# A change to a kernel

A Trainium2 kernel in raw Bass. Each change is traced through the code before it is run; then its result is given, and at the end why.

## The inputs

From the reference program:

~~~python
kernel_name = 'mk_decoder_preln_d2_seqx_r4_66f58d'
~~~

The reference program's inputs, by name, type and shape:

~~~text
x: float32 [8, 512, 256]
ctx_1024: float32 [8, 512, 256]
mask_BxS2_bf1: bool [8, 512]
L0_attn_q_w: float32 [256, 256]
L0_attn_q_b: float32 [256]
L0_attn_k_w: float32 [256, 256]
L0_attn_k_b: float32 [256]
L0_attn_v_w: float32 [256, 256]
L0_attn_v_b: float32 [256]
L0_attn_pk_w: float32 [256, 256]
L0_attn_pk_b: float32 [256]
L0_attn_pv_w: float32 [256, 256]
L0_attn_pv_b: float32 [256]
L0_xattn_W_q: float32 [256, 256]
L0_xattn_W_kv: float32 [256, 512]
L0_xattn_W_c: float32 [256, 256]
L0_ffn_w_gate: float32 [1024, 256]
L0_ffn_w_up: float32 [1024, 256]
L0_ffn_w_down: float32 [256, 1024]
L1_attn_W_qkv: float32 [256, 3072]
L1_attn_W_out: float32 [1024, 256]
L1_xattn_Wq: float32 [256, 256]
L1_xattn_bq: float32 [256]
L1_xattn_Wk: float32 [256, 256]
L1_xattn_bk: float32 [256]
L1_xattn_Wv: float32 [256, 256]
L1_xattn_bv: float32 [256]
L1_xattn_Wo: float32 [256, 256]
L1_xattn_bo: float32 [256]
L1_ffn_router_W: float32 [256, 8]
L1_ffn_router_b: float32 [8]
L1_ffn_W1: float32 [8, 256, 1024]
L1_ffn_b1: float32 [8, 1024]
L1_ffn_W2: float32 [8, 1024, 256]
L1_ffn_b2: float32 [8, 256]
~~~

## The kernel

This version passes the check below. Parts that the changes do not touch are left out, as marked.

~~~python
from contextlib import ExitStack
import numpy as np
import concourse.bass as bass
from concourse import mybir
F32 = mybir.dt.float32
BF16 = mybir.dt.bfloat16
F32R = mybir.dt.float32r
I32 = mybir.dt.int32
U32 = mybir.dt.uint32
U8 = mybir.dt.uint8
ALU = mybir.AluOpType
ACT = mybir.ActivationFunctionType
AX = mybir.AxisListType
P = 128
B, T, C = 8, 512, 256
NT = T // P
KC = C // P
NX = B * NT
H = 16
EPS = 1e-5
MASKED = -1e9
NEG = -1e30
class Loop:
    def __init__(self, sem, per, before=0):
        self.sem, self.per, self.before = sem, per, before
# ... lines 26 to 36 left out
class Space:
    def __init__(self, nc, ctx, name):
        self.nc, self.ctx, self.name, self.sems = nc, ctx, name, []
    def sb(self, name, shape, dt=F32):
        return self.ctx.enter_context(self.nc.sbuf_tensor(f"{self.name}_{name}", shape, dt))
    def ps(self, name, shape, dt=F32):
        return self.ctx.enter_context(self.nc.psum_tensor(f"{self.name}_{name}", shape, dt))
# ... lines 44 to 91 left out
def spread_attention(nc, name, x_mem, consts, wq_d, wk_d, wv_d, wo_d, ctx_d, rope, mask_d):
    D, R, PAIRS, GROUPS = 16, 2, H // 2, H // 4
# ... lines 94 to 97 left out
    NQK = 4
# ... lines 99 to 102 left out
    at = {}
    for b in range(B):
# ... lines 105 to 130 left out
        for m, ts in enumerate(((-14.4, -12.8), (1.6, 3.2))):
            for part, t in enumerate(ts):
                at[("v", b, m, part)] = o + t
        for c, t in enumerate((24.9, 39.2)):
            at[("back", b, c)] = o + t
# ... lines 136 to 150 stand in the diff
    last_part = {"qk": KC - 1, "v": 1, "out": 1}
    def in_order(kinds, when=lambda st: at[st]):
        return sorted((st for st in at if st[0] in kinds), key=when)
    def counted(steps):
        return {st: n + 1 for n, st in enumerate(steps)}
    def finishing(steps):
        return [st for st in steps if st[0] not in last_part or st[3] == last_part[st[0]]]
    RINGED = ("norm", "qk", "rot", "v", "turn", "back", "out", "mt")
    BY_ACT = ("norm", "qk", "v", "back", "value")
    ACT_DMA = [("stack", 0, 0, 3), ("mdma", 0, 0)]
    pe_steps = in_order(RINGED + ("max", "exact", "value"))
# ... lines 162 to 171 left out
    for n, st in enumerate(pe_steps):
        if st[0] in ("max", "exact"):
# ... lines 174 to 182 left out
    for st in pe_steps:
        if st[0] in ("max", "exact"):
            slot[st] = len(seen) % SLOTS
            reused[st] = seen[-SLOTS] if len(seen) >= SLOTS else None
            seen.append(st)
# ... lines 188 to 208 stand in the diff
            pt_slot[st], pt_freed[st] = pt_free.pop(0)
# ... lines 210 to 213 left out
    with ExitStack() as ctx:
        s = Space(nc, ctx, name)
        h_tok = x_mem[:, 0:NT, :]
        hT, cT = s.sb("hT", [P, KC, T]), s.sb("cT", [P, 2, KC, T])
        wq, wk, wv, wo = (s.sb(n, [P, KC, H * D]) for n in ("wq", "wk", "wv", "wo"))
        cos, sin, turnm = s.sb("cos", [P, T]), s.sb("sin", [P, T]), s.sb("turnm", [P, P])
        rows, rsin = s.sb("rows", [P, 2, T]), s.sb("rsin", [P, 2, T])
        parts = s.sb("parts", [P, NQK, 2, T], F32R)
        qs, ks = s.sb("qs", [P, PAIRS, T], F32R), s.sb("ks", [P, PAIRS, T], F32R)
        ones = s.sb("ones", [2, T], F32R)
        nmax = s.sb("nmax", [P, 2, 4, 2 * NT])
# ... lines 225 to 231 left out
        m8, mall, m8r = s.sb("m8", [P, B, T], U8), s.sb("mall", [P, T], BF16), s.sb("m8r", [B, T], U8)
        qmask, kmask = s.sb("qmask", [B, T], F32R), s.sb("kmask", [B, T], F32R)
        S = s.ps("S", [P, SLOTS, R, 512])
        W = s.ps("W", [P, BANKS, 512])
        s_load, s_set, s_pad, s_qmask, s_init = s.sem("load"), s.sem("set"), s.sem("pad"), s.sem("qmask"), s.sem("init")
        s_early, s_ones, s_mask, s_wv, s_stack_act, s_mrow_act = (s.sem(n) for n in ("early", "ones", "mask", "wv_in", "stack_act", "mrow_act"))
        s_wk, s_wq, s_rot, s_m8, s_lows = (s.sem(n) for n in ("wk_in", "wq_in", "rot_in", "m8_in", "lows_in"))
        s_ctx = [s.sem(f"ctx{n}") for n in range(2)]
        s_stack, s_mrow = [s.sem(f"stack{g}") for g in range(GROUPS)], [s.sem(f"mrow{g}") for g in range(GROUPS)]
        s_full, s_act, s_dve = s.sem("full"), s.sem("by_act"), s.sem("by_dve")
        s_guarded, s_maxed, s_scored, s_exped, s_valued = (s.sem(n) for n in ("guarded", "maxed", "scored", "exped", "valued"))
        s_stat, s_root, s_htok, s_high, s_mhi, s_inv = (s.sem(n) for n in ("stat", "root", "htok", "high", "mhi", "inv"))
        s_rope, s_mall = s.sem("rope"), s.sem("mall")
        NDMA, FEWER = 16 * 16, 4 * 16
        ROPE = 4
        def roped(eng, b, n, short=0):
            if (b, n) == (0, 0):
                eng.wait_ge(s_early, ROPE - short)
# ... lines 250 to 270 stand in the diff
                for e in range(2):
                    eng.dma_start(qs[64 * r + QROWS + e:64 * r + QROWS + e + 1, 2 * g:2 * g + 2, :].bitcast(F32),
                                  mrow[32 * e + 8 * r:32 * e + 8 * r + 8, g % 2, :].bitcast(F32)).then_inc(sem, 16)
        def pe_program(pe):
            def free_bank(st):
                before = emptied[st]
                if before:
                    if before[0] in BY_ACT:
                        pe.wait_ge(s_act, nth_act[before])
                    else:
                        pe.wait_ge(s_dve, nth_dve[before])
# ... lines 282 to 290 left out
            for st in pe_steps:
# ... lines 292 to 388 left out
                elif kind == "v":
# ... lines 390 to 396 left out
                                      start=(kc == 0), stop=(kc == KC - 1))
# ... lines 398 to 405 stand in the diff
                if kind == "exact":
# ... lines 407 to 416 left out
                elif kind == "mt":
                    act.wait_ge(s_full, nth_full[st])
                    if nth_mhi[st] > 1:
                        act.wait_ge(s_dve, nth_dve[("mt", b, n - 1) if n else ("mt", b - 1, GROUPS - 1)])
# ... lines 421 to 439 left out
                elif kind == "high":
                    roped(act, b, n, 1)
# ... lines 442 to 444 left out
                    act.copy(parts[:, n, 0, :], rows[:, n % 2, :]).then_inc(s_high, 1)
                elif kind == "v":
                    act.wait_ge(s_full, nth_full[st])
                    if b >= 2:
# ... lines 449 to 456 stand in the diff
                elif kind == "back":
# ... lines 458 to 461 left out
        def dve_program(dve):
            for st in dve_steps:
                kind, b, n = st[:3]
                src = W[:, bank[first_part(st)], :] if first_part(st) in bank else None
                if kind == "max":
# ... lines 467 to 470 left out
                    if b == 0 and n == 0:
                        dve.wait_ge(s_init, 1)
                    dve.wait_ge(s_guarded, nth_max[st])
                    dve.tensor_reduce(nmax[:, g % 2, 0:R, n % PER_G], S[:, slot[st], :, :], AX.X, ALU.max, negate=True).then_inc(s_maxed, 1)
                elif kind == "stat":
# ... lines 476 to 478 left out
                    if n == NT - 1:
# ... lines 480 to 491 stand in the diff
                    dve.wait_ge(s_mhi, nth_mhi[st])
# ... lines 493 to 495 left out
                    dve.scalar_tensor_tensor(out=mrow[:, n % 2, :], in0=mhi[:, :].bitcast(F32), scalar=lows[:, 0:1], in1=src[0:64, 0:P],
                                             op0=ALU.mult, op1=ALU.add).then_inc(s_dve, 1)
                elif kind == "rot":
# ... lines 499 to 504 left out
                    dve.tensor_tensor(rsin[:, n % 2, :], src, sin[:, :], ALU.mult).then_inc(s_dve, 1)
                elif kind == "cosine":
                    dve.wait_ge(s_rot, 48)
                    dve.wait_ge(s_act, nth_act[("qk", b, n, KC - 1)])
                    dve.tensor_tensor(parts[:, n, 1, :].bitcast(F32), rows[:, n % 2, :], cos[:, :], ALU.mult).then_inc(s_early, 1)
                elif kind == "rope":
                    row, low = rows[:, n % 2, :], parts[:, n, 1, :]
# ... lines 512 to 529 left out
                elif kind == "out":
                    dve.wait_ge(s_full, nth_full[st])
                    xt = x_mem[:, NT + b * NT + 2 * n:NT + b * NT + 2 * n + 2, :]
                    dve.tensor_tensor(xt, src.rearrange("p (i c) -> p i c", c=C), xt, ALU.add).then_inc(s_dve, 1)
        def pool_program(pool):
# ... lines 535 to 540 left out
            for st in pool_steps:
                kind, b, n = st[:3]
                if kind == "root":
# ... lines 544 to 548 left out
                    pool.tensor_tensor(rstd[:, :], rstd[:, :], half[:, :], ALU.pow).then_inc(s_root, 1)
                    pool.wait_ge(s_root, 4 * b + 2)
# ... lines 551 to 568 stand in the diff
                            pool.wait_ge(s_early, ROPE)
                        pool.tensor_copy(mall[:, :], m8[:, b, :]).then_inc(s_mall, 1)
                    if n % 2 == 0:
                        pool.wait_ge(s_mall, b + 1)
                        pool.tensor_tensor(row, row, mall[:, :], ALU.mult).then_inc(s_rope, 1)
                    else:
                        pool.sem_inc(s_rope, 1)
                    pool.wait_ge(s_high, nth_high[("high", b, n)])
                    if b:
                        for g in (n // 2 * 2, n // 2 * 2 + 1):
# ... lines 579 to 589 stand in the diff
            sp.wait_ge(s_init, 4)
            for r in range(R):
                sp.dma_start(ks[64 * r + QROWS:64 * r + MROWS, :, :].bitcast(F32),
                             ones[:, :].bitcast(F32).unsqueeze(1).to_broadcast([2, PAIRS, T])).then_inc(s_ones, 16)
                for stack, row in ((qs, qmask), (ks, kmask)):
                    sp.dma_start(stack[64 * r + 3 * D:64 * r + 3 * D + 1, :, :].bitcast(F32),
                                 row[0:1, :].bitcast(F32).unsqueeze(1).to_broadcast([1, PAIRS, T])).then_inc(s_mask, 16)
            for st in sp_steps:
                kind, b, n = st[:3]
                if kind == "ctx":
                    if b == 0:
                        continue
# ... lines 602 to 604 left out
                elif kind == "stack":
# ... lines 606 to 613 stand in the diff
                                     row[b:b + 1, :].bitcast(F32).unsqueeze(1).to_broadcast([1, 2, T])).then_inc(s_stack[g], 16)
                elif kind == "mdma":
                    sp.wait_ge(s_dve, nth_dve[("mt", b, n)])
# ... lines 617 to 634 left out
def window_attention(nc, name, x_mem, consts, wq_d, wk_d, wv_d, wo_d, ctx_d, rope, bias_d):
    D, R, PAIRS, GROUPS = 16, 2, H // 2, H // 4
# ... lines 637 to 641 left out
    NQK = 4
# ... lines 643 to 645 left out
    scale = float(D) ** -0.5
# ... lines 647 to 654 stand in the diff
        for i in range(NT):
            at[("stat", b, i)] = o - 35.4 + i
        at[("root", b, 0)] = o - 31.0
        at[("htok", b, 0)] = o - 29.0
        at[("norm", b, 0)] = o - 25.3
        at[("norm", b, 1)] = o - 23.2
        for n, t in zip(QK_ORDER, (-24.0, -20.0, -16.0, -12.0)):
            for part in range(KC):
                at[("qk", b, n, part)] = o + t + part + 0.5
            at[("rot", b, n)] = o + t + 2.5
# ... lines 665 to 675 left out
        for u in range(UNITS):
            at[("cover_exact", b, u)] = o + u
            at[("cover_max", b, u)] = o + u - LEAD + 0.02
            at[("exact", b, u)] = o + u + 0.04
            at[("max", b, u)] = o + u - LEAD + 0.06
        for m, t in enumerate((-13.0, -9.0)):
            for part in range(2):
                at[("v", b, m, part)] = o + t + 0.4 + 0.3 * part
        for c, t in enumerate((18.7, 26.7)):
            at[("back", b, c)] = o + t
# ... lines 686 to 700 stand in the diff
    last_part = {"qk": KC - 1, "v": 1, "out": 1}
    def in_order(kinds, when=lambda st: at[st]):
        return sorted((st for st in at if st[0] in kinds), key=when)
    def counted(steps):
        return {st: n + 1 for n, st in enumerate(steps)}
    def finishing(steps):
        return [st for st in steps if st[0] not in last_part or st[3] == last_part[st[0]]]
    RINGED = ("norm", "qk", "rot", "v", "turn", "back", "out", "mt", "fix")
    BY_ACT = ("norm", "qk", "v", "back", "value")
    ACT_DMA = [("stack", 0, 0, 3), ("mdma", 0, 0)]
    COVERS = ("cover_max", "cover_exact")
    pe_steps = in_order(RINGED + COVERS + ("max", "exact", "value"))
# ... lines 713 to 722 left out
    for n, st in enumerate(pe_steps):
        if st[0] in COVERS + ("max", "exact"):
# ... lines 725 to 733 left out
    for st in pe_steps:
        if st[0] in COVERS:
# ... lines 736 to 738 left out
            seen.append(st)
# ... lines 740 to 750 stand in the diff
    nth_high = counted([st for st in act_steps if st[0] == "high"])
    nth_mhi = counted([st for st in act_steps if st[0] == "mt"])
    nth_turn = counted([st for st in dve_steps if st[0] == "turn"])
# ... lines 754 to 760 stand in the diff
            pt_slot[st], pt_freed[st] = pt_free.pop(0)
# ... lines 762 to 766 left out
    with ExitStack() as ctx:
        s = Space(nc, ctx, name)
        h_tok = x_mem[:, 0:NT, :]
        hT, cT = s.sb("hT", [P, KC, T]), s.sb("cT", [P, 2, KC, T])
        wq, wk, wv, wo = (s.sb(n, [P, KC, H * D]) for n in ("wq", "wk", "wv", "wo"))
        cos, sin, turnm = s.sb("cos", [P, T]), s.sb("sin", [P, T]), s.sb("turnm", [P, P])
        rows, rsin = s.sb("rows", [P, 2, T]), s.sb("rsin", [P, 2, T])
        parts = s.sb("parts", [P, NQK, 2, T], F32R)
        qs, ks = s.sb("qs", [P, PAIRS, T], F32R), s.sb("ks", [P, PAIRS, T], F32R)
        ones = s.sb("ones", [2, T], F32R)
        nmax = s.sb("nmax", [P, 2, 4, 2 * NT])
        mhi, mrow, lows = s.sb("mhi", [64, P], F32R), s.sb("mrow", [64, 2, P], F32R), s.sb("lows", [64, 1])
        PT = s.sb("PT", [P, PTS, R, T])
        V = s.sb("V", [P, 2, NT, H, 2 * D])
        Oraw, O, OT = s.sb("Oraw", [P, 2, T]), s.sb("O", [P, NT, C]), s.sb("OT", [P, KC, T])
# ... lines 782 to 788 stand in the diff
        S = s.ps("S", [P, SLOTS, R, 512])
        W = s.ps("W", [P, BANKS, 512])
        s_load, s_set, s_pad, s_ones, s_init = s.sem("load"), s.sem("set"), s.sem("pad"), s.sem("ones"), s.sem("init")
        s_early, s_wv, s_stack_act, s_mrow_act = (s.sem(n) for n in ("early", "wv_in", "stack_act", "mrow_act"))
        s_wk, s_wq, s_rot, s_lows, s_bqk, s_bo = (s.sem(n) for n in ("wk_in", "wq_in", "rot_in", "lows_in", "bqk_in", "bo_in"))
        s_band, s_cast, s_bqs, s_wide, s_bias = s.sem("band_in"), s.sem("cast"), s.sem("bqs"), s.sem("wide"), s.sem("bias")
        s_ctx = [s.sem(f"ctx{n}") for n in range(2)]
        s_stack, s_mrow = [s.sem(f"stack{g}") for g in range(GROUPS)], [s.sem(f"mrow{g}") for g in range(GROUPS)]
        s_full, s_act, s_dve = s.sem("full"), s.sem("by_act"), s.sem("by_dve")
        s_guarded, s_maxed, s_scored, s_exped, s_valued = (s.sem(n) for n in ("guarded", "maxed", "scored", "exped", "valued"))
        s_stat, s_root, s_htok, s_high, s_mhi, s_inv = (s.sem(n) for n in ("stat", "root", "htok", "high", "mhi", "inv"))
        s_rope = s.sem("rope")
        NDMA, FEWER = 12 * 16, 0
        ROPE = 3
        def roped(eng, b, n, short=0):
            if (b, n) == (0, 0):
                eng.wait_ge(s_early, ROPE - short)
# ... lines 806 to 826 stand in the diff
                for e in range(2):
                    eng.dma_start(qs[64 * r + QROWS + e:64 * r + QROWS + e + 1, 2 * g:2 * g + 2, :].bitcast(F32),
                                  mrow[32 * e + 8 * r:32 * e + 8 * r + 8, g % 2, :].bitcast(F32)).then_inc(sem, 16)
        def pe_program(pe):
            def free_bank(st):
                before = emptied[st]
                if before:
                    if before[0] in BY_ACT:
                        pe.wait_ge(s_act, nth_act[before])
                    else:
                        pe.wait_ge(s_dve, nth_dve[before])
# ... lines 838 to 846 left out
            for st in pe_steps:
# ... lines 848 to 854 stand in the diff
                        rows_r = slice(HALF * r, HALF * r + HALF)
                        for h in range(2):
                            pe.matmul(dst[HALF * h:HALF * h + HALF, r, :], ident_bf[rows_r, rows_r],
                                      band[rows_r, h, t:t + 2, :].rearrange("p i c -> p (i c)"), start=True, stop=False, skip_group_check=True)
# ... lines 859 to 971 left out
                elif kind == "v":
# ... lines 973 to 980 left out
                    if part == 1:
# ... lines 982 to 989 stand in the diff
                if kind == "exact":
# ... lines 991 to 993 left out
                    else:
                        act.wait_ge(s_cast, 1)
# ... lines 996 to 1002 left out
                elif kind == "mt":
                    act.wait_ge(s_full, nth_full[st])
                    if nth_mhi[st] > 1:
                        act.wait_ge(s_dve, nth_dve[("mt", b, n - 1) if n else ("mt", b - 1, GROUPS - 1)])
                    act.copy(mhi[:, :], src[0:64, 0:P]).then_inc(s_mhi, 1)
                elif kind == "htok":
                    act.wait_ge(s_root, 4 * (b + 1))
                    if b:
                        act.wait_ge(s_full, nth_full[("norm", b - 1, KC - 1)])
                    for i in range(NT):
                        act.activation(h_tok[:, i, :], x_mem[:, NT + b * NT + i, :], ACT.Identity, bias=shift[:, i:i + 1],
                                       scale=rstd[:, i:i + 1]).then_inc(s_htok, 1)
                elif kind == "norm":
# ... lines 1016 to 1019 left out
                elif kind == "qk":
                    act.wait_ge(s_full, nth_full[st])
                    before = ("rope", b, n - 2) if n >= 2 else ("rope", b - 1, n + 2)
# ... lines 1023 to 1029 stand in the diff
                    act.activation(rows[:, n % 2, :], src, ACT.Identity, bias=bqk[:, KC + c:KC + c + 1] if n % 2 else bqs[:, c:c + 1],
                                   scale=1.0 if n % 2 else scale).then_inc(s_act, 1)
                elif kind == "high":
                    roped(act, b, n, 1)
# ... lines 1034 to 1036 left out
                    act.copy(parts[:, n, 0, :], rows[:, n % 2, :]).then_inc(s_high, 1)
                elif kind == "v":
                    act.wait_ge(s_full, nth_full[st])
                    if b >= 2:
# ... lines 1041 to 1048 stand in the diff
                elif kind == "back":
                    act.wait_ge(s_full, nth_full[st])
# ... lines 1051 to 1053 left out
        def dve_program(dve):
            for st in dve_steps:
                kind, b, n = st[:3]
                src = W[:, bank[first_part(st)], :] if first_part(st) in bank else None
                if kind == "max":
# ... lines 1059 to 1062 left out
                    if b == 0 and n == 0:
                        dve.wait_ge(s_init, 1)
                    dve.wait_ge(s_guarded, nth_max[st])
                    p, t = unit(n)
                    n0 = p % 2 * NT + 2 * t
# ... lines 1068 to 1077 stand in the diff
                        dve.wait_ge(s_root, 4 * b)
                    dve.bn_stats(stats[:, n, :], x_mem[:, NT + b * NT + n, :]).then_inc(s_stat, 1)
                    if n == NT - 1:
# ... lines 1081 to 1091 stand in the diff
                    dve.wait_ge(s_mhi, nth_mhi[st])
# ... lines 1093 to 1095 left out
                    dve.scalar_tensor_tensor(out=mrow[:, n % 2, :], in0=mhi[:, :].bitcast(F32), scalar=lows[:, 0:1], in1=src[0:64, 0:P],
                                             op0=ALU.mult, op1=ALU.add).then_inc(s_dve, 1)
                elif kind == "rot":
# ... lines 1099 to 1104 left out
                    dve.tensor_tensor(rsin[:, n % 2, :], src, sin[:, :], ALU.mult).then_inc(s_dve, 1)
# ... lines 1106 to 1109 left out
                elif kind == "rope":
                    row, low = rows[:, n % 2, :], parts[:, n, 1, :]
# ... lines 1112 to 1134 left out
        def pool_program(pool):
# ... lines 1136 to 1141 left out
            for st in pool_steps:
# ... lines 1143 to 1154 left out
                elif kind == "bias":
                    pool.wait_ge(s_htok, NT * (b + 1))
                    pool.wait_ge(s_dve, nth_dve[("fix", 0, 0)])
                    xt = x_mem[:, NT + b * NT:NT + (b + 1) * NT, :]
                    pool.tensor_tensor(xt, xt, bo[:, :].unsqueeze(1).to_broadcast([P, NT, C]), ALU.add).then_inc(s_bias, 1)
                else:
                    row, base = rows[:, n % 2, :], ROPE * (nth_rope[st] - 1)
# ... lines 1162 to 1171 stand in the diff
                        for g in (n // 2 * 2, n // 2 * 2 + 1):
                            stacked(pool, b - 1, g)
                    pool.tensor_tensor(parts[:, n, 1, :], row, parts[:, n, 0, :].bitcast(F32), ALU.subtract).then_inc(s_rope, 1)
# ... lines 1175 to 1190 stand in the diff
                sp.dma_start(ks[HALF * r + QROWS:HALF * r + MROWS, :, :].bitcast(F32),
                             ones[:, :].bitcast(F32).unsqueeze(1).to_broadcast([2, PAIRS, T])).then_inc(s_ones, 16)
            for st in sp_steps:
                kind, b, n = st[:3]
                if kind == "ctx":
                    if b == 0:
                        continue
# ... lines 1198 to 1200 left out
                elif kind == "stack":
# ... lines 1202 to 1209 stand in the diff
        with nc.Block() as block:
# ... lines 1211 to 1226 left out
def self_attention(nc, x_mem, consts, wq_d, wk_d, wv_d, wo_d):
    D = 64
# ... lines 1229 to 1274 left out
    RINGED = ("q", "k", "v", "norm", "mt", "sum", "out")
# ... lines 1276 to 1281 left out
    for kind in ("exact", "max", "av", "sum"):
        counted[kind] = lambda k, kind=kind: k == kind
    class Pass:
        def __init__(self, which, prev=None):
# ... lines 1286 to 1297 left out
    with ExitStack() as ctx:
        s = Space(nc, ctx, "self1")
        h_tok = x_mem[:, 0:NT, :]
        wq, wk, wv = (s.sb(n, [P, KC, H * D], F32R) for n in ("wq", "wk", "wv"))
# ... lines 1302 to 1305 left out
        nmax = s.sb("nmax", [P, NT, P])
        mrow = s.sb("mrow", [P, T], F32R)
        ones_r, ones = s.sb("ones_r", [P, P], F32R), s.sb("ones", [P, D])
# ... lines 1309 to 1319 left out
        s_load, s_set, s_cast, s_low = s.sem("load"), s.sem("set"), s.sem("cast"), s.sem("low")
# ... lines 1321 to 1595 left out
    def __init__(self, s, tensor, banks, steps, drained_by, before=None):
        self.tensor, self.banks, self.steps = tensor, banks, steps
        self.before = before or self
# ... lines 1599 to 1602 left out
        for st, e in zip(steps, self.who):
# ... lines 1604 to 1619 left out
    def wait_full(self, eng, it, st, iterations=0):
        self.full.wait(eng, it, self.place[st] + 1 + iterations * self.full.per)
    def wait_drained(self, eng, it, st, iterations=0):
# ... lines 1623 to 1625 left out
BAND = LOOKBACK + P
# ... lines 1627 to 1653 left out
        bias, shift, phrase = s.sb("bias", [P, 2, BAND]), s.sb("shift", [P, BAND]), s.sb("phrase", [P, BAND])
# ... lines 1655 to 1659 left out
        pair, epair, nmax = s.sb("pair", [P, NT, 2]), s.sb("epair", [P, NT, 2]), s.sb("nmax", [P, NT])
# ... lines 1661 to 1666 left out
        S = s.ps("S", [P, NT, 512])
# ... lines 1668 to 1675 left out
        s_stat = Loop(s.sem("stat"), 2 * NT)
# ... lines 1677 to 1894 left out
INNER = 1024
# ... lines 1896 to 1915 left out
        wq = {n: s.sb("wq_" + n, [P, 2 * INNER], BF16) for n in names}
        part, mean, winv = s.sb("part", [P, 3]), s.sb("mean", [P, 3]), s.sb("winv", [P, 3])
        ones = s.sb("ones", [P, P])
# ... lines 1919 to 1942 left out
        s_stat = Loop(s.sem("stat"), 2 * NT)
# ... lines 1944 to 2201 left out
        later32, later, ones = s.sb("later32", [P, P]), s.sb("later", [P, P], BF16), s.sb("ones", [P, P], BF16)
# ... lines 2203 to 2205 left out
        row = s.sb("row", [P, NX])
# ... lines 2207 to 2375 left out
    s_turned, s_moved, s_first, s_act, s_dve, s_second, s_y = (s.sem(n) for n in ("turned", "moved", "first", "by_act", "by_dve", "second", "y"))
# ... lines 2377 to 2504 left out
def build(nc, a, outs, phases=("band", "cross0", "ffn", "self", "cross1", "moe")):
    with ExitStack() as ctx:
# ... lines 2507 to 2530 left out
        if "band" in phases:
# ... lines 2532 to 2538 left out
            self_attention(nc, x_mem, consts, a["L1_attn_W_q"], a["L1_attn_W_k"], a["L1_attn_W_v"], a["L1_attn_W_out"])
# ... lines 2540 to 2546 stand in the diff
            with nc.Block() as block:
# ... lines 2548 to 2551 left out
def rotation_tables():
    D = C // H
    f = np.float32
    d = np.arange(P) % 32 // 2
# ... lines 2556 to 2570 left out
def spread_order():
    D = C // H
# ... lines 2573 to 2604 left out
def laid_out(inputs):
# ... lines 2606 to 2618 left out
    qkv = a["L1_attn_W_qkv"].reshape(C, -1, 3)
    for n, name in enumerate("qkv"):
        m[f"L1_attn_W_{name}"] = qkv[:, :, n]
    m["L1_attn_W_out"] = a["L1_attn_W_out"]
    for n in "qkvo":
# ... lines 2624 to 2629 stand in the diff
    return {k: np.ascontiguousarray(v) for k, v in m.items()}
# ... lines 2631 to 2642 left out
~~~

## The check

Each version is built for the chip and then run in the instruction-level simulator with its race detector on. The run must end, and the outputs must be finite and agree with the reference within bounds. A version can fail by a data race, a semaphore race, a deadlock, NaN or inf, wrong values, a read of memory that it has not written, or a refusal by the build. The simulator fills memory that was never written with NaN and refuses most reads of bytes that still belong to an earlier tile.

## Change 1, to the kernel above

~~~diff
--- before.py
+++ after.py
@@ -136,15 +136,21 @@
         for m, ts in enumerate(((41.6, 42.0), (43.2, 43.25))):
             for part, t in enumerate(ts):
                 at[("out", b, m, part)] = o + t
-    start = {("htok", 0, 0): -29.2, ("norm", 0, 0): -28.0, ("norm", 0, 1): -27.9,
-             ("rot", 0, 1): -29.0, ("rope", 0, 1): -28.9, ("high", 0, 1): -27.6,
-             ("cosine", 0, 0): -27.3, ("rot", 0, 0): -27.0, ("rope", 0, 0): -26.65, ("high", 0, 0): -26.9,
-             ("rot", 0, 3): -26.4, ("rope", 0, 3): -26.0, ("high", 0, 3): -25.8,
-             ("rot", 0, 2): -25.5, ("rope", 0, 2): -25.4, ("high", 0, 2): -25.0}
-    for n, t in ((1, -30.0), (0, -27.5), (3, -27.2), (2, -26.3)):
+    start = {("root", 0, 0): -31.5, ("htok", 0, 0): -31.1, ("root", 1, 0): -31.0, ("htok", 1, 0): -28.3,
+             ("init", 0, 0): -31.4, ("cosine", 0, 0): -29.65,
+             ("rot", 0, 1): -29.5, ("rope", 0, 1): -29.6, ("high", 0, 1): -29.15,
+             ("rot", 0, 0): -29.4, ("rope", 0, 0): -29.0, ("high", 0, 0): -29.0,
+             ("rot", 0, 3): -28.2, ("rope", 0, 3): -28.0, ("high", 0, 3): -27.8,
+             ("rot", 0, 2): -27.7, ("rope", 0, 2): -27.5, ("high", 0, 2): -26.5, ("mall", 0, 0): -30.95, ("cast", 0, 0): -30.9}
+    for c in range(KC):
+        start[("norm", 0, c)] = -30.9 + 0.1 * c
+    for i in range(NT):
+        start[("stat", 0, i)] = -40.0 + i
+        start[("stat", 1, i)] = -31.2 + 0.05 * i
+    for n, t in ((1, -30.0), (0, -29.8), (3, -28.8), (2, -28.0)):
         for part in range(KC):
             start[("qk", 0, n, part)] = t + 0.1 * part
-    for m, t in enumerate((-29.5, -28.5)):
+    for m, t in enumerate((-29.2, -28.5)):
         for part in range(2):
             start[("v", 0, m, part)] = t + 0.1 * part
     at.update(start)
@@ -188,21 +194,21 @@
     def soon(st, lag):
         return min(at[st] + lag, next_use.get(st, 1e9) - 0.01)
     act_steps = in_order(("exact", "htok", "high", "mt") + BY_ACT)
-    act_steps = sorted(act_steps + ACT_DMA, key=lambda st: -26.5 if st[0] == "stack" else at[st])
+    act_steps = sorted(act_steps + ACT_DMA, key=lambda st: -28.95 if st[0] == "stack" else at[st])
     act_steps = [st for st in act_steps if st in finishing(act_steps) and (st[0] != "value" or st[3] == NT - 1)]
     dve_kinds = ("rot", "turn", "out", "mt")
     dve_steps = finishing(in_order(("max", "stat") + dve_kinds, lambda st: soon(st, 0.3) if st[0] in dve_kinds else at[st]))
-    dve_steps = sorted(dve_steps + [("cosine", 0, 0), ("rope", 0, 0)],
+    dve_steps = sorted(dve_steps + [("cosine", 0, 0), ("rope", 0, 0), ("init", 0, 0), ("cast", 0, 0)],
                        key=lambda st: soon(st, 0.3) if st[0] in dve_kinds else at[st])
     nth_act = counted([st for st in act_steps if st[0] in BY_ACT])
     nth_dve = counted([st for st in dve_steps if st[0] in dve_kinds])
     nth_high = counted([st for st in act_steps if st[0] == "high"])
     nth_mhi = counted([st for st in act_steps if st[0] == "mt"])
     nth_turn = counted([st for st in dve_steps if st[0] == "turn"])
-    pool_steps = in_order(("root", "rope"))
+    pool_steps = in_order(("root", "rope", "mall"))
     pool_steps.remove(("rope", 0, 0))
     nth_rope = counted([st for st in pool_steps if st[0] == "rope"])
-    sp_steps = [st for st in in_order(("ctx", "stack", "mdma")) if st not in ACT_DMA]
+    sp_steps = [st for st in in_order(("ctx", "stack", "mdma")) if st not in ACT_DMA + [("stack", 0, 0, 1)]]
     pt_slot, pt_freed, pt_free = {}, {}, [(n, None) for n in range(PTS)]
     for st in pe_steps:
         if st[0] == "exact":
@@ -250,21 +256,22 @@
             else:
                 eng.wait_ge(s_rope, ROPE * nth_rope[("rope", b, n)] - short)
         def stacked(eng, b, g):
-            eng.wait_ge(s_stack[g], NDMA * (b + 1) - FEWER - (3 * 16 if g == 0 else 0))
+            eng.wait_ge(s_stack[g], NDMA * (b + 1) - FEWER - (4 * 16 if g == 0 else 0))
             if b == 0 and g == 0:
-                eng.wait_ge(s_stack_act, 3 * 16)
+                eng.wait_ge(s_stack_act, 4 * 16)
         def rows_in(eng, b, g):
             if (b, g) == (0, 0):
                 eng.wait_ge(s_mrow_act, 64)
             else:
                 eng.wait_ge(s_mrow[g], 64 * (b + (g > 0)))
-        def stack_dmas(eng, st, sem):
-            g, (which, r) = st[2], ((1, 0), (1, 1), (0, 0), (0, 1))[st[3]]
+        def stack_dmas(eng, g, which, r, parts_of, sem):
             qk = g // 2 * 2 + which
             stack = (qs, ks)[which]
             pair = slice(2 * g, 2 * g + 2)
             from_ = slice(64 * (g % 2) + 32 * r, 64 * (g % 2) + 32 * r + 32)
             for j, e in enumerate((0, 0, 1) if which else (0, 1, 0)):
+                if e not in parts_of:
+                    continue
                 eng.dma_start(stack[64 * r + j * D:64 * r + (j + 1) * D, pair, :].bitcast(F32), parts[from_, qk, e, :].bitcast(F32)).then_inc(sem, 16)
         def maxima_dmas(eng, g, sem):
             for r in range(R):
@@ -398,8 +405,8 @@
                     if part == 1:
                         m.then_inc(s_full, 1)
         def act_program(act):
+            act.dma_start(wq[:, :, :], wq_d.rearrange("(k p) n -> p k n", p=P)).then_inc(s_wq, 16)
             act.dma_start(wv[:, :, :], wv_d.rearrange("(k p) n -> p k n", p=P)).then_inc(s_wv, 16)
-            act.dma_start(wq[:, :, :], wq_d.rearrange("(k p) n -> p k n", p=P)).then_inc(s_wq, 16)
             for st in act_steps:
                 kind, b, n = st[:3]
                 src = W[:, bank[first_part(st)], :] if first_part(st) in bank else None
@@ -449,8 +456,9 @@
                         act.wait_ge(s_valued, nth_value[("value", b - 2, GROUPS - 1, 2 * n + 1)])
                     act.copy(V[:, b % 2, 2 * n:2 * n + 2, :, 0:D], src.rearrange("p (i h d) -> p i h d", i=2, d=D)).then_inc(s_act, 1)
                 elif kind == "stack":
-                    roped(act, b, 0)
-                    stack_dmas(act, st, s_stack_act)
+                    act.wait_ge(s_high, nth_high[("high", b, 0)])
+                    for r in range(R):
+                        stack_dmas(act, 0, 0, r, (0,), s_stack_act)
                 elif kind == "mdma":
                     act.wait_ge(s_dve, nth_dve[("mt", b, n)])
                     maxima_dmas(act, n, s_mrow_act)
@@ -480,12 +488,13 @@
                         dve.wait_ge(s_stat, 2 * NT * b + NT)
                         for i in range(NT):
                             dve.bn_aggr(mv[:, i, :], stats[:, i, :]).then_inc(s_stat, 1)
-                        if b == 0:
-                            dve.memset(nmax[:, :, :, :], 0.0).then_inc(s_init, 1)
-                            dve.memset(ones[:, :].bitcast(F32), 1.0).then_inc(s_init, 1)
-                            dve.wait_ge(s_qmask, 16)
-                            dve.tensor_copy(qmask[:, :], m8r[:, :]).then_inc(s_init, 1)
-                            dve.tensor_scalar(kmask[:, :], m8r[:, :], -MASKED, MASKED, ALU.mult, ALU.add).then_inc(s_init, 1)
+                elif kind == "init":
+                    dve.memset(nmax[:, :, :, :], 0.0).then_inc(s_init, 1)
+                    dve.memset(ones[:, :].bitcast(F32), 1.0).then_inc(s_init, 1)
+                elif kind == "cast":
+                    dve.wait_ge(s_qmask, 16)
+                    dve.tensor_copy(qmask[:, :], m8r[:, :]).then_inc(s_init, 1)
+                    dve.tensor_scalar(kmask[:, :], m8r[:, :], -MASKED, MASKED, ALU.mult, ALU.add).then_inc(s_init, 1)
                 elif kind == "mt":
                     if b == 0 and n == 0:
                         dve.wait_ge(s_lows, 16)
@@ -551,18 +560,24 @@
                     pool.tensor_tensor(shift[:, :], mv[:, :, 0], rstd[:, :], ALU.mult).then_inc(s_root, 1)
                     pool.wait_ge(s_root, 4 * b + 3)
                     pool.tensor_tensor(shift[:, :], shift[:, :], minus[:, :], ALU.mult).then_inc(s_root, 1)
-                    if b == 0:
-                        pool.wait_ge(s_m8, 16)
-                        pool.tensor_copy(mall[:, :], m8[:, b, :]).then_inc(s_mall, 1)
+                elif kind == "mall":
+                    pool.wait_ge(s_m8, 16)
+                    pool.tensor_copy(mall[:, :], m8[:, b, :]).then_inc(s_mall, 1)
                 else:
                     row, base = rows[:, n % 2, :], ROPE * (nth_rope[st] - 1)
                     if b == 0:
                         pool.wait_ge(s_rot, 48)
                     pool.wait_ge(s_act, nth_act[("qk", b, n, KC - 1)])
-                    pool.wait_ge(s_dve, nth_dve[("rot", b, n)])
-                    pool.tensor_tensor(row, row, cos[:, :], ALU.mult).then_inc(s_rope, 1)
+                    if (b, n) == (0, 1):
+                        turned = parts[:, n, 1, :].bitcast(F32)
+                    else:
+                        turned = row
+                        pool.wait_ge(s_dve, nth_dve[("rot", b, n)])
+                    pool.tensor_tensor(turned, row, cos[:, :], ALU.mult).then_inc(s_rope, 1)
                     pool.wait_ge(s_rope, base + 1)
-                    pool.tensor_tensor(row, row, rsin[:, n % 2, :], ALU.add).then_inc(s_rope, 1)
+                    if (b, n) == (0, 1):
+                        pool.wait_ge(s_dve, nth_dve[("rot", b, n)])
+                    pool.tensor_tensor(row, turned, rsin[:, n % 2, :], ALU.add).then_inc(s_rope, 1)
                     pool.wait_ge(s_rope, base + 2)
                     if n == 0:
                         if b == 1:
@@ -579,11 +594,11 @@
                             stacked(pool, b - 1, g)
                     pool.tensor_tensor(parts[:, n, 1, :], row, parts[:, n, 0, :].bitcast(F32), ALU.subtract).then_inc(s_rope, 1)
         def sp_program(sp):
+            sp.dma_start(m8r[:, :], mask_d).then_inc(s_qmask, 16)
             sp.dma_start(wk[:, :, :], wk_d.rearrange("(k p) n -> p k n", p=P)).then_inc(s_wk, 16)
             sp.dma_start(cT[:, 0, :, :], ctx_d[0].rearrange("(k p) t -> p k t", p=P)).then_inc(s_ctx[0], 16)
             for t, d in zip((turnm, sin, cos), rope[::-1]):
                 sp.dma_start(t[:, :], d).then_inc(s_rot, 16)
-            sp.dma_start(m8r[:, :], mask_d).then_inc(s_qmask, 16)
             sp.dma_start(m8[:, :, :], mask_d.unsqueeze(0).partition_broadcast(P)).then_inc(s_m8, 16)
             sp.dma_start(lows[:, :], consts["lows_d"]).then_inc(s_lows, 16)
             sp.dma_start(wo[:, :, :], wo_d.rearrange("(k p) n -> p k n", p=P)).then_inc(s_load, 16)
@@ -606,8 +621,18 @@
                     g, (which, r) = n, ((1, 0), (1, 1), (0, 0), (0, 1))[st[3]]
                     if b and st[3] == 0:
                         sp.wait_ge(s_scored, nth_exact[("exact", b - 1, PER_G * g + PER_G - 1)])
+                    if (b, g) == (0, 0):
+                        for e in range(2):
+                            if which and e == 0:
+                                sp.wait_ge(s_high, nth_high[("high", b, which)])
+                            elif e:
+                                roped(sp, b, which)
+                            for r in range(R):
+                                if which or e:
+                                    stack_dmas(sp, g, which, r, (e,), s_stack[g])
+                        continue
                     roped(sp, b, g // 2 * 2 + which)
-                    stack_dmas(sp, st, s_stack[g])
+                    stack_dmas(sp, g, which, r, (0, 1), s_stack[g])
                     if b:
                         stack, row = ((qs, qmask), (ks, kmask))[which]
                         sp.dma_start(stack[64 * r + 3 * D:64 * r + 3 * D + 1, 2 * g:2 * g + 2, :].bitcast(F32),
@@ -647,8 +672,8 @@
     def unit(u):
         return u // PER_G * 2 + u % 2, u // 2 % 2
     at = {}
-    at[("wide", 0, 0)] = -15.0
-    at[("fix", 0, 0)] = -14.0
+    at[("wide", 0, 0)] = -7.5
+    at[("fix", 0, 0)] = -2.5
     for b in range(B):
         o = UNITS * b
         at[("ctx", b, 0)] = o - 36.0
@@ -686,15 +711,21 @@
         for m, t in enumerate((27.4, 31.4)):
             for part in range(2):
                 at[("out", b, m, part)] = o + t + 0.3 * part
-    start = {("htok", 0, 0): -29.2, ("norm", 0, 0): -28.0, ("norm", 0, 1): -27.9,
-             ("rot", 0, 1): -29.0, ("rope", 0, 1): -28.9, ("high", 0, 1): -27.6,
-             ("cosine", 0, 0): -27.3, ("rot", 0, 0): -27.0, ("rope", 0, 0): -26.65, ("high", 0, 0): -26.9,
-             ("rot", 0, 3): -26.4, ("rope", 0, 3): -26.0, ("high", 0, 3): -25.8,
-             ("rot", 0, 2): -25.5, ("rope", 0, 2): -25.4, ("high", 0, 2): -25.0}
-    for n, t in ((1, -30.0), (0, -27.5), (3, -27.2), (2, -26.3)):
+    start = {("root", 0, 0): -31.5, ("htok", 0, 0): -31.1, ("root", 1, 0): -31.0, ("htok", 1, 0): -28.3,
+             ("init", 0, 0): -31.4, ("cosine", 0, 0): -29.65,
+             ("rot", 0, 1): -29.5, ("rope", 0, 1): -29.6, ("high", 0, 1): -29.15,
+             ("rot", 0, 0): -29.4, ("rope", 0, 0): -29.0, ("high", 0, 0): -29.0,
+             ("rot", 0, 3): -28.2, ("rope", 0, 3): -28.0, ("high", 0, 3): -27.8,
+             ("rot", 0, 2): -27.7, ("rope", 0, 2): -27.5, ("high", 0, 2): -26.5, ("cast", 0, 0): -28.9, ("bias", 0, 0): 2.0}
+    for c in range(KC):
+        start[("norm", 0, c)] = -30.9 + 0.1 * c
+    for i in range(NT):
+        start[("stat", 0, i)] = -40.0 + i
+        start[("stat", 1, i)] = -31.2 + 0.05 * i
+    for n, t in ((1, -30.0), (0, -29.8), (3, -28.8), (2, -28.0)):
         for part in range(KC):
             start[("qk", 0, n, part)] = t + 0.1 * part
-    for m, t in enumerate((-29.5, -28.5)):
+    for m, t in enumerate((-29.2, -28.5)):
         for part in range(2):
             start[("v", 0, m, part)] = t + 0.1 * part
     at.update(start)
@@ -740,11 +771,11 @@
     def soon(st, lag):
         return min(at[st] + lag, next_use.get(st, 1e9) - 0.01)
     act_steps = in_order(("exact", "htok", "high", "mt") + BY_ACT)
-    act_steps = sorted(act_steps + ACT_DMA, key=lambda st: -26.5 if st[0] == "stack" else at[st])
+    act_steps = sorted(act_steps + ACT_DMA, key=lambda st: -28.95 if st[0] == "stack" else at[st])
     act_steps = [st for st in act_steps if st in finishing(act_steps) and (st[0] != "value" or st[3] == NT - 1)]
     dve_kinds = ("rot", "turn", "out", "mt", "fix")
     dve_steps = finishing(in_order(("max", "stat", "wide") + dve_kinds, lambda st: soon(st, 0.3) if st[0] in dve_kinds else at[st]))
-    dve_steps = sorted(dve_steps + [("cosine", 0, 0), ("rope", 0, 0)],
+    dve_steps = sorted(dve_steps + [("cosine", 0, 0), ("rope", 0, 0), ("init", 0, 0), ("cast", 0, 0)],
                        key=lambda st: soon(st, 0.3) if st[0] in dve_kinds else at[st])
     nth_act = counted([st for st in act_steps if st[0] in BY_ACT])
     nth_dve = counted([st for st in dve_steps if st[0] in dve_kinds])
@@ -754,7 +785,7 @@
     pool_steps = in_order(("root", "rope", "bias"))
     pool_steps.remove(("rope", 0, 0))
     nth_rope = counted([st for st in pool_steps if st[0] == "rope"])
-    sp_steps = [st for st in in_order(("ctx", "stack", "mdma")) if st not in ACT_DMA]
+    sp_steps = [st for st in in_order(("ctx", "stack", "mdma")) if st not in ACT_DMA + [("stack", 0, 0, 1)]]
     pt_slot, pt_freed, pt_free = {}, {}, [(n, None) for n in range(PTS)]
     for st in pe_steps:
         if st[0] == "exact":
@@ -782,7 +813,7 @@
         rinv = s.sb("rinv", [P, NT, 4])
         stats, mv, rstd, half, eps = s.sb("stats", [P, NT, 6]), s.sb("mv", [P, NT, 2]), s.sb("rstd", [P, NT]), s.sb("half", [P, NT]), s.sb("eps", [P, NT])
         minus, shift = s.sb("minus", [P, NT]), s.sb("shift", [P, NT])
-        bqk, bqs, bv = s.sb("bqk", [P, 2 * KC]), s.sb("bqs", [P, KC]), s.sb("bv", [P, KC])
+        bqk, bqs = s.sb("bqk", [P, 3 * KC]), s.sb("bqs", [P, KC])
         bvs, bo = s.sb("bvs", [P, KC, P]), s.sb("bo", [P, C])
         band = s.sb("band", [P, 2, 4, 2 * P], BF16)
         band32 = PT[:, 0:2, :, :].rearrange("p h r (i c) -> p h (r i) c", i=2)
@@ -806,21 +837,22 @@
             else:
                 eng.wait_ge(s_rope, ROPE * nth_rope[("rope", b, n)] - short)
         def stacked(eng, b, g):
-            eng.wait_ge(s_stack[g], NDMA * (b + 1) - FEWER - (3 * 16 if g == 0 else 0))
+            eng.wait_ge(s_stack[g], NDMA * (b + 1) - FEWER - (4 * 16 if g == 0 else 0))
             if b == 0 and g == 0:
-                eng.wait_ge(s_stack_act, 3 * 16)
+                eng.wait_ge(s_stack_act, 4 * 16)
         def rows_in(eng, b, g):
             if (b, g) == (0, 0):
                 eng.wait_ge(s_mrow_act, 64)
             else:
                 eng.wait_ge(s_mrow[g], 64 * (b + (g > 0)))
-        def stack_dmas(eng, st, sem):
-            g, (which, r) = st[2], ((1, 0), (1, 1), (0, 0), (0, 1))[st[3]]
+        def stack_dmas(eng, g, which, r, parts_of, sem):
             qk = g // 2 * 2 + which
             stack = (qs, ks)[which]
             pair = slice(2 * g, 2 * g + 2)
             from_ = slice(64 * (g % 2) + 32 * r, 64 * (g % 2) + 32 * r + 32)
             for j, e in enumerate((0, 0, 1) if which else (0, 1, 0)):
+                if e not in parts_of:
+                    continue
                 eng.dma_start(stack[64 * r + j * D:64 * r + (j + 1) * D, pair, :].bitcast(F32), parts[from_, qk, e, :].bitcast(F32)).then_inc(sem, 16)
         def maxima_dmas(eng, g, sem):
             for r in range(R):
@@ -848,7 +880,7 @@
                 kind, b, n = st[:3]
                 if kind in COVERS:
                     t = unit(n)[1] + (kind == "cover_exact")
-                    if st == pe_steps[0]:
+                    if st == ("cover_max", 0, 0):
                         pe.wait_ge(s_cast, 1)
                     dst = free_slot((kind[6:], b, n))
                     for r in range(R):
@@ -982,8 +1014,8 @@
                         m.then_inc(s_full, 1)
         act_qk = [st for st in act_steps if st[0] == "qk"]
         def act_program(act):
+            act.dma_start(wq[:, :, :], wq_d.rearrange("(k p) n -> p k n", p=P)).then_inc(s_wq, 16)
             act.dma_start(wv[:, :, :], wv_d.rearrange("(k p) n -> p k n", p=P)).then_inc(s_wv, 16)
-            act.dma_start(wq[:, :, :], wq_d.rearrange("(k p) n -> p k n", p=P)).then_inc(s_wq, 16)
             for st in act_steps:
                 kind, b, n = st[:3]
                 src = W[:, bank[first_part(st)], :] if first_part(st) in bank else None
@@ -1023,7 +1055,7 @@
                     if before in at:
                         roped(act, *before[1:])
                     if b == 0 and st == act_qk[0]:
-                        act.wait_ge(s_bqk, 64)
+                        act.wait_ge(s_bqk, 16)
                         act.activation(bqs[:, :], bqk[:, 0:KC], ACT.Identity, scale=scale).then_inc(s_bqs, 1)
                         act.wait_ge(s_bqs, 1)
                     c = n // 2
@@ -1041,8 +1073,9 @@
                         act.wait_ge(s_valued, nth_value[("value", b - 2, GROUPS - 1, 2 * n + 1)])
                     act.copy(V[:, b % 2, 2 * n:2 * n + 2, :, 0:D], src.rearrange("p (i h d) -> p i h d", i=2, d=D)).then_inc(s_act, 1)
                 elif kind == "stack":
-                    roped(act, b, 0)
-                    stack_dmas(act, st, s_stack_act)
+                    act.wait_ge(s_high, nth_high[("high", b, 0)])
+                    for r in range(R):
+                        stack_dmas(act, 0, 0, r, (0,), s_stack_act)
                 elif kind == "mdma":
                     act.wait_ge(s_dve, nth_dve[("mt", b, n)])
                     maxima_dmas(act, n, s_mrow_act)
@@ -1068,10 +1101,11 @@
                     dve.tensor_reduce(nmax[:, g % 2, 0:R, n0:n0 + 2], S[:, slot[st], :, :].rearrange("p r (i c) -> p r i c", i=2),
                                       AX.X, ALU.max, negate=True).then_inc(s_maxed, 1)
                 elif kind == "wide":
-                    dve.wait_ge(s_bo, 48)
-                    dve.tensor_copy(bvs[:, :, :], bv[:, :].unsqueeze(2).to_broadcast([P, KC, P])).then_inc(s_wide, 1)
+                    dve.wait_ge(s_bqk, 16)
+                    dve.tensor_copy(bvs[:, :, :], bqk[:, 2 * KC:3 * KC].unsqueeze(2).to_broadcast([P, KC, P])).then_inc(s_wide, 1)
                 elif kind == "fix":
                     dve.wait_ge(s_full, nth_full[st])
+                    dve.wait_ge(s_bo, 16)
                     dve.tensor_tensor(bo[:, :], src[:, 0:C], bo[:, :], ALU.add).then_inc(s_dve, 1)
                 elif kind == "stat":
                     if b and n == 0:
@@ -1081,11 +1115,12 @@
                         dve.wait_ge(s_stat, 2 * NT * b + NT)
                         for i in range(NT):
                             dve.bn_aggr(mv[:, i, :], stats[:, i, :]).then_inc(s_stat, 1)
-                        if b == 0:
-                            dve.memset(nmax[:, :, :, :], 0.0).then_inc(s_init, 1)
-                            dve.memset(ones[:, :].bitcast(F32), 1.0).then_inc(s_init, 1)
-                            dve.wait_ge(s_band, 16)
-                            dve.tensor_copy(band[:, :, :, :], band32).then_inc(s_cast, 1)
+                elif kind == "init":
+                    dve.memset(nmax[:, :, :, :], 0.0).then_inc(s_init, 1)
+                    dve.memset(ones[:, :].bitcast(F32), 1.0).then_inc(s_init, 1)
+                elif kind == "cast":
+                    dve.wait_ge(s_band, 16)
+                    dve.tensor_copy(band[:, :, :, :], band32).then_inc(s_cast, 1)
                 elif kind == "mt":
                     if b == 0 and n == 0:
                         dve.wait_ge(s_lows, 16)
@@ -1162,10 +1197,16 @@
                     if b == 0:
                         pool.wait_ge(s_rot, 48)
                     pool.wait_ge(s_act, nth_act[("qk", b, n, KC - 1)])
-                    pool.wait_ge(s_dve, nth_dve[("rot", b, n)])
-                    pool.tensor_tensor(row, row, cos[:, :], ALU.mult).then_inc(s_rope, 1)
+                    if (b, n) == (0, 1):
+                        turned = parts[:, n, 1, :].bitcast(F32)
+                    else:
+                        turned = row
+                        pool.wait_ge(s_dve, nth_dve[("rot", b, n)])
+                    pool.tensor_tensor(turned, row, cos[:, :], ALU.mult).then_inc(s_rope, 1)
                     pool.wait_ge(s_rope, base + 1)
-                    pool.tensor_tensor(row, row, rsin[:, n % 2, :], ALU.add).then_inc(s_rope, 1)
+                    if (b, n) == (0, 1):
+                        pool.wait_ge(s_dve, nth_dve[("rot", b, n)])
+                    pool.tensor_tensor(row, turned, rsin[:, n % 2, :], ALU.add).then_inc(s_rope, 1)
                     pool.wait_ge(s_rope, base + 2)
                     pool.wait_ge(s_high, nth_high[("high", b, n)])
                     if b:
@@ -1175,16 +1216,12 @@
         def sp_program(sp):
             sp.dma_start(wk[:, :, :], wk_d.rearrange("(k p) n -> p k n", p=P)).then_inc(s_wk, 16)
             sp.dma_start(cT[:, 0, :, :], ctx_d[0].rearrange("(k p) t -> p k t", p=P)).then_inc(s_ctx[0], 16)
-            for n, d in enumerate(bias_d[:2]):
-                for c in range(KC):
-                    sp.dma_start(bqk[:, n * KC + c:n * KC + c + 1], d[c * P:(c + 1) * P].unsqueeze(1)).then_inc(s_bqk, 16)
+            sp.dma_start(bqk[:, :], bias_d[0]).then_inc(s_bqk, 16)
             for t, d in zip((turnm, sin, cos), rope[::-1]):
                 sp.dma_start(t[:, :], d).then_inc(s_rot, 16)
             sp.dma_start(band32, consts["window_band"]).then_inc(s_band, 16)
             sp.dma_start(lows[:, :], consts["lows_d"]).then_inc(s_lows, 16)
-            for c in range(KC):
-                sp.dma_start(bv[:, c:c + 1], bias_d[2][c * P:(c + 1) * P].unsqueeze(1)).then_inc(s_bo, 16)
-            sp.dma_start(bo[:, :], bias_d[3].unsqueeze(0).partition_broadcast(P)).then_inc(s_bo, 16)
+            sp.dma_start(bo[:, :], bias_d[1].unsqueeze(0).partition_broadcast(P)).then_inc(s_bo, 16)
             sp.dma_start(wo[:, :, :], wo_d.rearrange("(k p) n -> p k n", p=P)).then_inc(s_load, 16)
             sp.wait_ge(s_init, 2)
             for r in range(R):
@@ -1202,8 +1239,18 @@
                     g, (which, r) = n, ((1, 0), (1, 1), (0, 0), (0, 1))[st[3]]
                     if b and st[3] == 0:
                         sp.wait_ge(s_scored, nth_exact[("exact", b - 1, PER_G * g + PER_G - 1)])
+                    if (b, g) == (0, 0):
+                        for e in range(2):
+                            if which and e == 0:
+                                sp.wait_ge(s_high, nth_high[("high", b, which)])
+                            elif e:
+                                roped(sp, b, which)
+                            for r in range(R):
+                                if which or e:
+                                    stack_dmas(sp, g, which, r, (e,), s_stack[g])
+                        continue
                     roped(sp, b, g // 2 * 2 + which)
-                    stack_dmas(sp, st, s_stack[g])
+                    stack_dmas(sp, g, which, r, (0, 1), s_stack[g])
                 elif kind == "mdma":
                     sp.wait_ge(s_dve, nth_dve[("mt", b, n)])
                     maxima_dmas(sp, n, s_mrow[n])
@@ -2540,7 +2587,7 @@
         if "cross1" in phases:
             window_attention(nc, "cross1", x_mem, consts, a["L1_xattn_WqT"], a["L1_xattn_WkT"], a["L1_xattn_WvT"], a["L1_xattn_WoT"],
                              a["ctx_T"], (a["cos1"], a["sin1"], a["turn1"]),
-                             (a["L1_xattn_bq"], a["L1_xattn_bk"], a["L1_xattn_bv"], a["L1_xattn_bo"]))
+                             (a["L1_xattn_bqkv"], a["L1_xattn_bo"]))
         if "moe" in phases:
             mixture(nc, x_all, consts, a, outs)
         else:
@@ -2624,6 +2671,7 @@
         order = spread if n in "qk" else slice(None)
         m[f"L1_xattn_W{n}T"] = a[f"L1_xattn_W{n}"].T[:, order]
         m[f"L1_xattn_b{n}"] = a[f"L1_xattn_b{n}"][order]
+    m["L1_xattn_bqkv"] = np.concatenate([m.pop(f"L1_xattn_b{n}").reshape(KC, P) for n in "qkv"]).T
     for n in ("router_W", "router_b", "W1", "b1", "W2", "b2"):
         m[f"L1_ffn_{n}"] = a[f"L1_ffn_{n}"]
     m["L1_ffn_W1"] = m["L1_ffn_W1"].reshape(-1, KC, P, D_FF).transpose(0, 2, 1, 3)
~~~

### Trace

**Step 1: inventory.**
- Cross0 `start`: retimes batch 0 steps and `root`, `htok`, `stat` of batch 1. It adds `init`, `cast` and `mall`.
- Cross0 lists: the ACT `stack` key becomes -28.95, DVE gains `init` and `cast`, Pool gains `mall`, and SP drops `("stack",0,0,1)`.
- `stacked`: 3*16 becomes 4*16. `stack_dmas` takes `g, which, r, parts_of`.
- ACT program: wq is loaded before wv, and `stack` waits on `s_high`.
- DVE: memsets and mask casts leave `stat` (`s_init`, `s_qmask`). Pool: `mall` is its own step (`s_m8`, `s_mall`).
- Pool rope (0,1): goes through `parts[:,1,1,:]`.
- SP: m8r is first, and batch 0 group 0 stacks are split by part.
- Host: `L1_xattn_bqkv`.

**Step 2: are the DMA counts right?** `(0, 1, 0)` for q has two e=0 copies. ACT issues them for r=0,1, so there are 4 DMAs and 64 on `s_stack_act`, as awaited. SP keeps `("stack",0,0,0)` (which=1) and `("stack",0,0,2)` (which=0). For k, e=0 gives 2x2=4 and e=1 gives 1x2=2. For q, e=1 gives 2. The total is 8.
Cross0 expects 256-64-64=128, which is 8 DMAs. Window expects 192-0-64=128, also 8. Batch 1 in cross0 adds 4x3+4 mask rows=16, and 512-128=384 is 24 DMAs. Each wait is on a full total.

**Step 3: do early stack DMAs read finished parts?** ACT waits `s_high` at `nth_high[("high",0,0)]`, which is 2 (high(0,1) at -29.15, high(0,0) at -29.0), and `stack` sits at -28.95 behind it. It sends only e=0, `parts[:,0,0,:]`, which `act.copy(parts[:, n, 0, :]...)` writes with that increment. SP's k e=0 waits for 1. Its e=1 uses `roped(sp,0,1)`, `s_rope` at one full ROPE, and q e=1 uses `s_early` ROPE. Every part is complete before its DMA. If padding memsets touch qs or ks before the Pool loop, ACT has already passed `s_root` 4 and, through high(0,1), `s_rope` ROPE-1; the memset lines are left out.

**Step 4: Pool rope (0,1).** It is the first Pool rope (-29.6), so base=0. The first product writes `parts[:,1,1,:]` while PE still reads row for `rot`, so both only read row. `pool.wait_ge(s_rope, base + 1)` orders the read of `turned`. `s_dve` for rot(0,1) then precedes the add that overwrites row, and the DVE rot result follows PE's read. The final subtract overwrites `turned` after `s_rope` base+2 and `s_high`. No DMA reads that part before `roped`. The fp32 bitcast output is on SBUF, legal for GpSimd; `cosine` writes the same kind of view from DVE.

**Step 5: does the new start deadlock?**
- PE: norm0, norm1, qk1, qk0, rot1, rot0, v0, qk3, v1, rot3, qk2, rot2.
- ACT: htok0, norms, qk1, qk0, high1, v0, high0, stack, qk3, v1, htok1, qk2, high3, high2.
- DVE: stat0, init, stat1, cast (cross0), cosine, rot1, rot0, rope0, then cast (window), rot3, rot2.
- Pool: root0, root1, mall, rope1, rope3, rope2.

cosine needs ACT qk0, which needs PE qk0 only. rot1 on DVE needs PE rot1. high1 needs Pool rope1 to the short count, which needs rot1. v0 in a two-bank ring needs rot1 emptied, which DVE does without waiting for v0. high0 needs DVE rope0's early operations, behind rot0, whose PE step comes before v0. qk3 on PE needs rot0 emptied, and ACT qk3 needs the full rope(0,1), whose subtract needs high1, already issued. qk2 on ACT needs `s_early` full, fed by high0. high3 needs rot3, which needs ACT qk3. No wait points backward. The true BANKS value is left out; more banks only loosen this.

**Step 6: statistics of batch 1 moved up.** stat(1,0) waits `s_root` 4, so stats and mv are free. Root(0) needs `s_stat` from batch 0 only. htok(1) waits `s_root` 8 and `s_full` of norm(0,1) before overwriting h_tok. Could root(1) overwrite rstd and shift while htok(0) reads them? The opening waits of root are left out. ACT htok(0) does not depend on root(1), so such a wait has no cycle. The batch order of these steps is unchanged, so any wait counted by batch keeps its meaning.

**Step 7: removed blocks.** The batch 0 block carried `s_init`, the `s_qmask` wait and, in window, the `s_band` wait. All move with their operations. nmax is zeroed at -31.4, before any max on the same DVE, and max waits `s_init` 1. SP waits `s_init` 4 (cross0) after queueing m8r, so DVE cast does not wait on a blocked SP; window waits 2. `mall` is ahead of Pool's ropes, so `s_mall` reaches 1 before a user needs it.

**Step 8: window cast and PT.** band32 aliases `PT[:, 0:2]`. Cast is at -28.9, behind rope0. Is the band read too soon? `if st == ("cover_max", 0, 0)` waits `s_cast`; the `cover_max` steps run at u-LEAD and this is the earliest cover. PE max at -LEAD needs stacks built after qk, so LEAD must lie well below 28 and the wait cannot block PE ahead of rot1. ACT's exact waits `s_cast` before writing PT.

**Step 9: biases.** Three reshapes (2,128) concatenate to (6,128), and `.T` gives (128,6), matching `bqk` [P, 6]. Column n*KC+c holds bias n, channels c*128 on. k uses KC+c and v uses 2KC:3KC. The spread permutation is applied before the pop. One DMA gives 16, as awaited by ACT and by `wide`; bo has one DMA and `fix` waits 16. `bo` is still in the dictionary and is index 1.

**Step 10: fix and bias order.** wide -7.5 precedes fix -2.5. Pool bias(0) at 2.0 waits for the fix on DVE, and fix needs nothing from Pool after 2.0. out(0) is at 27.4. Could bias(1) now come before bias(0) and satisfy an out wait early? Its default time is left out. UNITS is 16, so a default later than -14, where fix used to be, keeps bias(1) after 2.0. Nothing printed shows otherwise.

**Step 11: forecast.** No printed line gives a fault. The riskiest new access is the early e=0 stack DMA, closed by `act.wait_ge(s_high, nth_high[("high", b, 0)])`, with the 4+8 DMA split agreeing with `stacked`. The remaining risk is in unseen waits of norm, root and bias under the new order, where a data race would be the likeliest form. The version should pass.

Verdict before the run: it passes the check (chance of passing: 80 in 100).

### Result

The version passed the check. It also gave the right result on a Trainium2 chip.

## Why change 1 passed

A near version failed with a data race:

~~~text
RaceCondition: Single-core race (core 0)
READ(cross1_band) without proper synchronization with prior op WRITE(cross1_band) which is DVE instruction #2338, but this READ is only synchronized with DVE instructions through #2337.
Prior Instruction I-17127 : DVE TensorCopy wait:S[cross1_band_in]>=16 out=[dt.bfloat16@cross1_band_set:[[2048, 128], [1, 2048]]] in=[dt.float32@cross1_PT_set:[[8192, 128], [1, 2048]]]  update:S[cross1_cast]++1
[cut]
~~~

From that version to this one:

~~~diff
--- before.py
+++ after.py
@@ -881,5 +881,5 @@
                 if kind in COVERS:
                     t = unit(n)[1] + (kind == "cover_exact")
-                    if st == pe_steps[0]:
+                    if st == ("cover_max", 0, 0):
                         pe.wait_ge(s_cast, 1)
                     dst = free_slot((kind[6:], b, n))
~~~

The weakest place is the PE cover matmul, which reads `band` after DVE fills it in `dve.tensor_copy(band[:, :, :, :], band32)`. The change moves that copy out of the `stat` step of batch 0 into a `cast` step at -28.9, directly behind `("rope", 0, 0)` in the DVE order.

The near version guarded the read with `if st == pe_steps[0]:` inside `if kind in COVERS:`. In the window block the first PE step is now `("norm", 0, 0)` at -30.9, not a cover, so `pe.wait_ge(s_cast, 1)` is never issued. The message names the unguarded pair: the `cross1_band` read is synchronized with DVE only through #2337, while the TensorCopy that writes it is #2338. Likely #2337 is the last operation of DVE `rope(0,0)`, reached through ACT's `roped` wait.

`if st == ("cover_max", 0, 0):` names the first cover, so PE waits for the increment attached to the copy, and later covers follow on the same queue.

In the earlier passing kernel `("qk", 0, 1, 0)` at -30.0 likely also kept that wait from being issued. The copy then stood in `stat` at -32.4, ahead of the DVE rope work that PE waited on indirectly.

The rule comes from the code and the message: with no barrier between the two, a cross-engine read needs a wait, direct or indirect, that reaches as far as the writer. The near version on a chip: not run.

The trace in hindsight. Step 8 decided it: it asked whether the band is read too soon and quoted the line that closes it. It did not say that under the new order the old test `st == pe_steps[0]` matches no cover, and step 11 ranked the early stack DMA as riskier.

Step 8's "LEAD must lie well below 28" is a guess: LEAD is not printed, and the group 0 stacks need only qk 1 and qk 0. Steps 3, 5, 6 and 10 leaned on left-out memset lines, BANKS, root waits and the default `bias` time. The pass on these inputs shows no fault there in the simulator, and the chip gave the right result. The 4 + 8 DMA split and the 128, 384 totals recount correctly.

To carry over. When a schedule change moves a producer later, check that every one-time wait guarded by a position such as `pe_steps[0]` is still issued before the first consumer, since an indirect wait may now stop just short of the producer.
